# A change to a kernel

A Trainium2 kernel in raw Bass. Each change is traced through the code before it is run; then its result is given, and at the end why.

## The reference

~~~python
import numpy as np
import jax
import jax.numpy as jnp
def _softmax(x, axis=-1):
    return jax.nn.softmax(x, axis=axis)
def _gelu(x):
    return jax.nn.gelu(x, approximate=True)
def _silu(x):
    return jax.nn.silu(x)
def _sigmoid(x):
    return jax.nn.sigmoid(x)
def _layernorm(x, axis=-1, eps=1e-05):
    m = jnp.mean(x, axis=axis, keepdims=True)
    v = jnp.var(x, axis=axis, keepdims=True)
    return (x - m) / jnp.sqrt(v + eps)
def _scatter_add(tgt, idx, src, axis=0):
    return tgt.at[idx].add(src)
def _segment_sum(src, seg, n):
    return jax.ops.segment_sum(src, seg, n)
kernel_name = 'mk_adaln_d1_jaxref_r8_2eb056'
def setup_inputs(seed: int=0):
    np.random.seed(seed)
    _w = jnp.asarray
    def _L0_attn_setup():
        import math
        import jax, jax.numpy as jnp
        import numpy as np
        D_MODEL = 128
        N_HEADS = 16
        D_K = D_MODEL // N_HEADS
        D_C = 32
        B, S = (2, 256)
        key = jax.random.key(seed)
        ks = jax.random.split(key, 7)
        sd = lambda fan_in: 1.0 / math.sqrt(fan_in)
        return {'x': jax.random.normal(ks[0], (B, S, D_MODEL), dtype=jnp.float32), 'W_dq': jax.random.uniform(ks[1], (D_MODEL, D_C), minval=-sd(D_MODEL), maxval=sd(D_MODEL), dtype=jnp.float32), 'W_uq': jax.random.uniform(ks[2], (D_C, N_HEADS * D_K), minval=-sd(D_C), maxval=sd(D_C), dtype=jnp.float32), 'W_dkv': jax.random.uniform(ks[3], (D_MODEL, D_C), minval=-sd(D_MODEL), maxval=sd(D_MODEL), dtype=jnp.float32), 'W_uk': jax.random.uniform(ks[4], (D_C, N_HEADS * D_K), minval=-sd(D_C), maxval=sd(D_C), dtype=jnp.float32), 'W_uv': jax.random.uniform(ks[5], (D_C, N_HEADS * D_K), minval=-sd(D_C), maxval=sd(D_C), dtype=jnp.float32), 'W_o': jax.random.uniform(ks[6], (N_HEADS * D_K, D_MODEL), minval=-sd(N_HEADS * D_K), maxval=sd(N_HEADS * D_K), dtype=jnp.float32)}
    _L0_attn_in = _L0_attn_setup()
    def _L0_ffn_setup():
        import jax, jax.numpy as jnp
        import numpy as np
        B, T, C = (2, 64, 128)
        I = 512
        E = 8
        K = 2
        key = jax.random.key(seed)
        ks = jax.random.split(key, 8)
        s = 0.02
        return {'x': jax.random.normal(ks[0], (B, T, C), jnp.float32), 'Wr1': jax.random.normal(ks[1], (C, C // 4), jnp.float32) * s, 'br1': jnp.zeros((C // 4,), jnp.float32), 'Wr2': jax.random.normal(ks[2], (C // 4, E), jnp.float32) * s, 'br2': jnp.zeros((E,), jnp.float32), 'Ws1': jax.random.normal(ks[3], (C, I), jnp.float32) * s, 'bs1': jnp.zeros((I,), jnp.float32), 'Ws2': jax.random.normal(ks[4], (I, C), jnp.float32) * s, 'bs2': jnp.zeros((C,), jnp.float32), 'We1': jax.random.normal(ks[5], (E, C, I), jnp.float32) * s, 'be1': jnp.zeros((E, I), jnp.float32), 'We2': jax.random.normal(ks[6], (E, I, C), jnp.float32) * s, 'be2': jnp.zeros((E, C), jnp.float32)}
    _L0_ffn_in = _L0_ffn_setup()
    _L0_c = _w((lambda *s: np.random.randn(*s).astype(np.float32) * 0.05)(2, 128))
    _L0_wmod = _w((lambda *s: np.random.randn(*s).astype(np.float32) * 0.05)(128, 6 * 128) * 128 ** (-0.5))
    _d = {'L0_attn_x': _L0_attn_in['x'], 'L0_attn_W_dq': _L0_attn_in['W_dq'], 'L0_attn_W_uq': _L0_attn_in['W_uq'], 'L0_attn_W_dkv': _L0_attn_in['W_dkv'], 'L0_attn_W_uk': _L0_attn_in['W_uk'], 'L0_attn_W_uv': _L0_attn_in['W_uv'], 'L0_attn_W_o': _L0_attn_in['W_o'], 'L0_ffn_Wr1': _L0_ffn_in['Wr1'], 'L0_ffn_br1': _L0_ffn_in['br1'], 'L0_ffn_Wr2': _L0_ffn_in['Wr2'], 'L0_ffn_br2': _L0_ffn_in['br2'], 'L0_ffn_Ws1': _L0_ffn_in['Ws1'], 'L0_ffn_bs1': _L0_ffn_in['bs1'], 'L0_ffn_Ws2': _L0_ffn_in['Ws2'], 'L0_ffn_bs2': _L0_ffn_in['bs2'], 'L0_ffn_We1': _L0_ffn_in['We1'], 'L0_ffn_be1': _L0_ffn_in['be1'], 'L0_ffn_We2': _L0_ffn_in['We2'], 'L0_ffn_be2': _L0_ffn_in['be2'], 'L0_c': _L0_c, 'L0_wmod': _L0_wmod}
    _x0 = _d['L0_attn_x']
    _d['L0_attn_x'] = jax.random.normal(jax.random.fold_in(jax.random.key(seed), 1), (2, 1024, 128), dtype=_x0.dtype)
    del _x0
    return _d
def reference(L0_attn_x, L0_attn_W_dq, L0_attn_W_uq, L0_attn_W_dkv, L0_attn_W_uk, L0_attn_W_uv, L0_attn_W_o, L0_ffn_Wr1, L0_ffn_br1, L0_ffn_Wr2, L0_ffn_br2, L0_ffn_Ws1, L0_ffn_bs1, L0_ffn_Ws2, L0_ffn_bs2, L0_ffn_We1, L0_ffn_be1, L0_ffn_We2, L0_ffn_be2, L0_c, L0_wmod):
    def _L0_attn_ref(x, W_dq, W_uq, W_dkv, W_uk, W_uv, W_o):
        import math
        import jax, jax.numpy as jnp
        import numpy as np
        D_MODEL = 128
        N_HEADS = 16
        D_K = D_MODEL // N_HEADS
        D_C = 32
        B, S = (2, 256)
        Bx, Sx, _ = x.shape
        c_q = x @ W_dq
        Q = (c_q @ W_uq).reshape(Bx, Sx, N_HEADS, D_K)
        c_kv = x @ W_dkv
        K = (c_kv @ W_uk).reshape(Bx, Sx, N_HEADS, D_K)
        V = (c_kv @ W_uv).reshape(Bx, Sx, N_HEADS, D_K)
        scores = jnp.einsum('bqhd,bkhd->bhqk', Q, K) / math.sqrt(D_K)
        causal = jnp.tril(jnp.ones((Sx, Sx), dtype=bool))
        scores = jnp.where(causal, scores, -jnp.inf)
        attn = jax.nn.softmax(scores, axis=-1)
        out = jnp.einsum('bhqk,bkhd->bqhd', attn, V).reshape(Bx, Sx, N_HEADS * D_K)
        return out @ W_o
    def _L0_ffn_ref(x, Wr1, br1, Wr2, br2, Ws1, bs1, Ws2, bs2, We1, be1, We2, be2):
        import jax, jax.numpy as jnp
        import numpy as np
        B, T, C = (2, 64, 128)
        I = 512
        E = 8
        K = 2
        Bb, Tt, Cc = x.shape
        xf = x.reshape(-1, Cc)
        logits = jax.nn.relu(xf @ Wr1 + br1) @ Wr2 + br2
        gates = jax.nn.softmax(logits, axis=-1)
        tg, ti = jax.lax.top_k(gates, K)
        tg = jax.nn.softmax(tg / K, axis=-1)
        out = jax.nn.silu(xf @ Ws1 + bs1) @ Ws2 + bs2
        for e in range(E):
            h = jax.nn.silu(xf @ We1[e] + be1[e]) @ We2[e] + be2[e]
            w = jnp.sum(tg * (ti == e), axis=-1)
            out = out + w[:, None] * h
        return out.reshape(Bb, Tt, Cc)
    x = L0_attn_x
    mod = (_silu(L0_c) @ L0_wmod).reshape(L0_c.shape[0], 6, 1, -1)
    sa, ca, ga, sb, cb, gb = (mod[:, 0], mod[:, 1], mod[:, 2], mod[:, 3], mod[:, 4], mod[:, 5])
    ga = (2 * (ga >= 0) - 1) * jnp.maximum(jnp.abs(ga), 0.25)
    gb = (2 * (gb >= 0) - 1) * jnp.maximum(jnp.abs(gb), 0.25)
    h = _layernorm(x, axis=-1) * (1 + ca) + sa
    x = x + ga * _L0_attn_ref(h, L0_attn_W_dq, L0_attn_W_uq, L0_attn_W_dkv, L0_attn_W_uk, L0_attn_W_uv, L0_attn_W_o)
    h = _layernorm(x, axis=-1) * (1 + cb) + sb
    x = x + gb * _L0_ffn_ref(h, L0_ffn_Wr1, L0_ffn_br1, L0_ffn_Wr2, L0_ffn_br2, L0_ffn_Ws1, L0_ffn_bs1, L0_ffn_Ws2, L0_ffn_bs2, L0_ffn_We1, L0_ffn_be1, L0_ffn_We2, L0_ffn_be2)
    return x
_drawn_inputs = setup_inputs
def setup_inputs(seed=0):
    import zlib
    import numpy as np
    out = dict(_drawn_inputs(seed))
    spreads = {'L0_ffn_br1': (0.0, 2.0),
     'L0_ffn_br2': (0.0, 2.0),
     'L0_ffn_bs1': (0.0, 2.0),
     'L0_ffn_bs2': (0.0, 2.0),
     'L0_ffn_be1': (0.0, 2.0),
     'L0_ffn_be2': (0.0, 2.0)}
    factors = {'L0_attn_W_dq': 8.0,
     'L0_attn_W_uq': 8.0,
     'L0_attn_W_dkv': 8.0,
     'L0_attn_W_uk': 8.0,
     'L0_attn_W_uv': 8.0,
     'L0_attn_W_o': 8.0,
     'L0_ffn_Wr1': 31.125,
     'L0_ffn_Wr2': 15.67,
     'L0_ffn_Ws1': 26.184,
     'L0_ffn_Ws2': 17.798,
     'L0_ffn_We1': 25.163,
     'L0_ffn_We2': 18.665}
    for name, (base, spread) in spreads.items():
        noise = np.random.default_rng([zlib.crc32(name.encode()), seed]).standard_normal(out[name].shape)
        drawn = base * np.exp(spread * noise) if base else spread * noise
        out[name] = jnp.asarray(drawn.astype(out[name].dtype))
    for name, factor in factors.items():
        out[name] = (out[name] * factor).astype(out[name].dtype)
    return out
~~~

## The kernel

This version passes the check below. Parts that the changes do not touch are left out, as marked.

~~~python
from contextlib import ExitStack
import concourse.bass as bass
from concourse import mybir
ALU = mybir.AluOpType
ACT = mybir.ActivationFunctionType
AX_X = mybir.AxisListType.X
F32 = mybir.dt.float32
BF16 = mybir.dt.bfloat16
U32 = mybir.dt.uint32
I32 = mybir.dt.int32
P = 128
LOWEST = -3.0e38
ONES2 = 1.0019378662109375
EPS = 1e-5
HQ = 4
DK = 8
VW = 32
CROSS = 72
HALF = 512
QW = HQ * HALF
NBUF = 5
# ... lines 22 to 40 left out
MAXU = max_units()
SCORE = score_units()
# ... lines 43 to 71 left out
ROUTED = 39
# ... lines 73 to 79 left out
SEND_LAG, SEND_EVERY = 3, 4
NORM_AT = 6
VALUES_AT = 13
HI_AT, RES_AT, MID_AT, LOW_AT = 2, 3, 6, 7
def attention_order(tasks):
# ... lines 85 to 102 left out
    for _ in range(AHEAD):
# ... lines 104 to 108 left out
        for _ in range(3 if g < CATCH_UP else 1):
# ... lines 110 to 130 left out
    for i in range(ROUTED):
# ... lines 132 to 140 left out
        if i == ROUTED - 4:
# ... lines 142 to 144 left out
def unit_banks(units, turned_out):
    last_of, held, prior = {}, [], []
    last, chain, ring = False, 0, 0
    after = units.index(turned_out)
    lent = None
    for a, (kind, t, k) in enumerate(units):
# ... lines 151 to 156 left out
        elif a > after:
# ... lines 158 to 170 left out
def adaln_layer(nc, x, cT, wmod, wdqT, wdkvT, wuq, wuk, wuv, wo, wr1, br1, wr2, br2,
                ws1, ws2, bs2, we1, we2, be2, b1T, out):
    B, S, C = x.shape
    assert (B, S, C) == (2, 1024, 128)
    NT = B * S // P
    NE = we1.shape[0]
    FF = ws1.shape[1]
    NF = FF // P
# ... lines 179 to 197 left out
    RING = 3
# ... lines 199 to 202 left out
    SPARE = ROUTED - SLOTS * 2 // P
# ... lines 204 to 208 left out
    with ExitStack() as ctx:
        def sb(name, shape, dt):
            return ctx.enter_context(nc.sbuf_tensor(name, shape, dt))
        def sem(name):
            return ctx.enter_context(nc.semaphore(name))
        sc = ctx.enter_context(nc.psum_tensor("sc", [P, RING, 512], F32))
        mx = ctx.enter_context(nc.psum_tensor("mx", [P, RING, 512], F32))
        oacc = ctx.enter_context(nc.psum_tensor("oacc", [P, 2, 512], F32))
        aux = mx[:, 1:3, :]
        bank = [sc[:, 0, :], sc[:, 1, :], sc[:, 2, :], mx[:, 0, :]]
        unit = [(mx[:, 0, :], mx[:, 1, :], mx[:, 2, :], sc[:, 2, :], oacc[:, 0, :])[b] for b in HELD]
# ... lines 220 to 233 left out
        b1_sb = sb("b1_sb", [P, (NE + 1) * NF], F32)
        ident = sb("ident", [P, P], F32)
        identb = sb("identb", [P, P], BF16)
        after = sb("after", [P, HQ, P], BF16)
# ... lines 238 to 255 left out
        parts = sb("parts", [P, 2, 3, NT * P], BF16)
# ... lines 257 to 259 left out
        pr = sb("pr", [P, NBUF, HQ, HALF], F32)
# ... lines 261 to 273 left out
        ones3 = pr[0:3, NBUF - 1, 0, 0:HALF // 2].bitcast(BF16)
        aT = [hT[:, 1024:1536], hT[:, 1536:2048], hT[:, 1536:2048], osb[:, 0, :]]
        sT = [[pr[:, c, f, :] for f in range(NF)] for c in range(4)]
        weights = S3[:, 0:2, :, :].rearrange("p s a n -> p (s a n)").bitcast(F32).rearrange("p (e n) -> p e n", e=NE)
        free = parts[:, :, :, :].rearrange("p a b n -> p (a b n)")
        yk = free[:, 0:4 * NT * C].bitcast(F32).rearrange("p (n k c) -> p n k c", k=2, c=C)
# ... lines 280 to 282 left out
        xrow = sb("xrow", [P, XR, ROWW], F32)
        xTg = sb("xTg", [P, 2, C], F32)
        yout = attn
        junk = valt[:, :, :].rearrange("p n c -> p (n c)")[:, 0:(NE + SPARE) * ROWW].rearrange("p (r c) -> p r c", c=ROWW)
        junki = junk.bitcast(I32)
        rowsk = free[:, 0:2 * 16 * ROWW].bitcast(F32).rearrange("p (g n k c) -> p g n k c", g=2, n=4, k=2)
# ... lines 289 to 294 stand in the diff
        lg = sb("lg", [P, NT, NE], F32)
        gt = sb("gt", [P, NT, NE], F32)
        pg = sb("pg", [P, NT, 2], F32)
        gsm = sb("gsm", [P, NT], F32)
        top = sb("top", [P, NT, 8], F32)
        topi = sb("topi", [P, NT, 8], U32)
        topf = sb("topf", [P, NT, 2], F32)
        tw = sb("tw", [P, NT, 2], F32)
# ... lines 303 to 323 left out
        tile_i = sb("tile_i", [P, ROUTED], I32)
        tile_r = sb("tile_r", [P, ROUTED], I32)
        rowz = sb("rowz", [P, NE], I32)
        idle = sb("idle", [P, 256], F32)
        bcur = sb("bcur", [P, FREE, NF], F32)
        turned = sb("turned", [P, 2], F32)
        sh_up = sb("sh_up", [P, FF], F32)
        sh_dn = sb("sh_dn", [P, NF, C], F32)
# ... lines 332 to 336 left out
        names = """x_in0 x_in1 x_in2 x_in3 c_in wm_in0 wm_in1 wq_in wo_in w2_in k_out q_out parts_out0 parts_out1 ones_out first_in0 first_in1 s_in0 s_in1 s_in2 negrow y_out ew_in
            rows_in0 rows_in1 rows_in2 rows_in3 rows_in4 rows_in5 rows_in6 rows_in7 rows_in8 rows_in9 rows_in10 rows_in11 rows_in12 rows_in13 rows_in14 rows_in15
            y_stored0 y_stored1 y_stored2 y_stored3 y_stored4 y_stored5 y_stored6 y_stored7 y_stored8 y_stored9 y_stored10 y_stored11 y_stored12 y_stored13 y_stored14 y_stored15 y0_ready
            blank_ready filled rowz_ready x3_ready sent0 sent1 sent2 sent3 rowi_ready list_ready tile_ready
            shift_ready yk_in0 yk_in1 yk_in2 yk_in3 bg_ready chosen_ready rowmod_ready h2_ready
            xt_ready xt_done up_w down_w hid_ready y_done
            const_ready pad_ready chain_v chain_p chain_a cs_ready csb_ready comp_ready wqkv_ready mod_ready mod_done r1b_ready ones_ready
            var_ready std_ready xn_ready xT_ready hT_ready qk_ready hi_ready r1_ready mid_ready lo_ready
# ... lines 345 to 351 stand in the diff
        s_in = [s[f"s_in{k}"] for k in range(3)]
        rows_in = [s[f"rows_in{k}"] for k in range(XR)]
        sent = [s[f"sent{k}"] for k in range(4)]
        y_stored = [s[f"y_stored{k}"] for k in range(ROWS)]
        yk_in = [s[f"yk_in{k}"] for k in range(4)]
# ... lines 357 to 361 left out
        def freed(x):
            return (s["act_free"] if x in ON_ACT else s["aux_free"], FREED[x])
# ... lines 364 to 368 left out
        def _(sp):
# ... lines 370 to 415 left out
            def load(t):
                r3, b, _ = place_of(t)
# ... lines 418 to 423 left out
            def neg_rows(t, c):
                r3, _, _ = place_of(t)
# ... lines 426 to 456 left out
            for f in range(NF):
# ... lines 458 to 480 left out
            for i in range(FIRST_TILE[2], ROUTED):
                load_rows(i)
            for j in range(ROWS):
                sp.wait_ge(y_stored[j], 16 * len(range(j, ROUTED, ROWS)))
            for g in range(4):
                sp.dma_start(yk[:, 4 * g:4 * g + 4, :, :],
                             yd[0:2 * TOK, :].rearrange("(p n k) c -> p n k c", n=NT, k=2)[:, 4 * g:4 * g + 4, :, :]
                             ).then_inc(yk_in[g], 16)
# ... lines 489 to 494 left out
        def _(pool):
            link = [0]
            def chained(ins):
                link[0] += 1
                ins.then_inc(s["chain_p"], 1)
                pool.wait_ge(s["chain_p"], link[0])
            chained(pool.memset(ident[:, :], 0.0))
            chained(pool.affine_select(out=ident[:, :], in_=ident[:, :], compare_op=ALU.not_equal, fill=1.0,
                                       base=0, pattern=[[-1, P]], channel_multiplier=1))
            pool.tensor_copy(identb[:, :], ident[:, :]).then_inc(s["const_ready"], 1)
# ... lines 505 to 508 left out
            pool.affine_select(out=later[:, HALF - P:HALF], in_=later[:, HALF - P:HALF], compare_op=ALU.is_ge,
                               fill=LOWEST, base=0, pattern=[[-1, P]], channel_multiplier=1).then_inc(s["const_ready"], 1)
# ... lines 511 to 559 left out
            def values(t):
                _, b, u = place_of(t)
# ... lines 562 to 581 left out
            def second_normal(n):
                pool.tensor_scalar(xn[:, n, :], x_sb[:, n, :], mv[:, n, 0:1], rst[:, n:n + 1], ALU.subtract,
                                   ALU.mult).then_inc(s["xn2_ready"], 1)
            def scaled_rows(g):
                own = rowsk[:, g % 2, :, :, :]
                pool.wait_ge(s["rowm_ready"], 1)
# ... lines 588 to 597 left out
            def first_rows(g):
                own = rowsk[:, g % 2, :, :, :]
                pool.tensor_tensor(own[:, :, 0, 0:C], own[:, :, 0, 0:C],
                                   rowm[:, 0, g // 2:g // 2 + 1, :].broadcast_to([P, 4, C]), ALU.add).then_inc(s["h2_ready"], 1)
# ... lines 602 to 605 left out
            def add_bias(g):
                b = g // 2
                tiles = slice(4 * g, 4 * g + 4)
                pool.tensor_tensor(x_sb[:, tiles, :], x_sb[:, tiles, :],
                                   bg[:, b:b + 1, :].broadcast_to([P, 4, C]), ALU.add).then_inc(s["x3_ready"], 1)
# ... lines 611 to 621 left out
            split = []
            norms = []
            turned_rows = 0
            for kind, t, k in ORDER:
# ... lines 626 to 642 left out
                elif kind == "score":
# ... lines 644 to 663 left out
                    for n, step in split:
# ... lines 665 to 668 left out
                    split = [(n, step + 1) for n, step in split if step < LOW_AT]
# ... lines 670 to 673 left out
                elif kind == "pf" and t < 2:
                    first = max([at + SEND_LAG] + [x[0] + SEND_EVERY for x in sends])
                    sends += [(first + SEND_EVERY * m, (t, m // 2, m % 2)) for m in range(8)]
# ... lines 677 to 682 left out
                elif kind == "tail":
                    for _ in range(min(2, len(sends))):
# ... lines 685 to 687 left out
        def _(act):
# ... lines 689 to 697 left out
            def h_out(g):
# ... lines 699 to 701 left out
                act.activation(hT[:, 512 * g:512 * g + 512], bank[g % 2], ACT.Identity,
                               bias=modT[:, 0, g // 2:g // 2 + 1],
                               scale=scl[:, 0, g // 2:g // 2 + 1]).then_inc(s["hT_ready"], 1)
            def hi(n):
# ... lines 706 to 710 left out
                act.activation(parts[:, kq, 0, b * S + 512 * half:b * S + 512 * half + 512],
                               qk_bank[n % 3] if n < 4 else raw[n % 4], ACT.Copy).then_inc(s["hi_ready"], 1)
            def mid(n):
# ... lines 714 to 718 left out
                act.activation(parts[:, kq, 1, b * S + 512 * half:b * S + 512 * half + 512], r1[:, n % 2, :] if n < 4 else raw[n % 4],
                               ACT.Copy).then_inc(s["mid_ready"], 1)
            def v_out(g):
                act.wait_ge(s["v_ready"], g + 1)
                act.activation(
                    valt[:, 4 * g:4 * g + 4, :], bank[g].rearrange("p (n c) -> p n c", n=4),
                    ACT.Copy).then_inc(s["v_done"], 1)
# ... lines 726 to 740 left out
            def normalise(n):
                act.activation(xn[:, n, :], x_sb[:, n, :], ACT.Identity, bias=shift[:, n:n + 1], scale=rst[:, n:n + 1]
# ... lines 743 to 748 left out
            def exps(t, k):
                c, j, h, n, q0, w, _ = SCORE[k]
# ... lines 751 to 757 left out
                act.activation(pr[:, group % NBUF, h:h + n, at:at + w], src, ACT.Exp,
                               scale=float(DK) ** -0.5).then_inc(s["exp_done"], 1)
            def o_out(t, c):
# ... lines 761 to 763 left out
                for cols in ([slice(0, 256), slice(256, 512)] if (t, c) == (T - 1, 1) else [slice(0, 512)]):
                    act.activation(osb[:, c, cols], oacc[:, c, cols], ACT.Copy).then_inc(s["o_done"], 1)
            def raw_out(n, a):
                act.wait_ge(s["aux_ready"], a + 1)
                act.activation(raw[n % 4], unit[a], ACT.Copy).then_inc(s["act_free"], 1)
            def value_out(g, a):
                act.wait_ge(s["aux_ready"], a + 1)
                act.activation(valt[:, 4 * g:4 * g + 4, :], unit[a].rearrange("p (n c) -> p n c", n=4),
                               ACT.Copy).then_inc(s["act_free"], 1)
            def attn_turned(g, h, a):
                n, w = span(g, h)
                act.wait_ge(s["aux_ready"], a + 1)
                act.activation(aT[g][:, P * n - 512 * g:P * (n + w) - 512 * g], unit[a][:, 0:P * w],
                               ACT.Copy).then_inc(s["act_free"], 1)
            def hidden_turned(g, h, a):
# ... lines 779 to 781 left out
                act.activation(h2T[:, P * n:P * (n + w)], unit[a][:, 0:P * w], ACT.Identity,
                               bias=modT[:, 3, g // 2:g // 2 + 1],
                               scale=scl[:, 1, g // 2:g // 2 + 1]).then_inc(s["act_free"], 1)
            def router_relu(g, h, a):
# ... lines 786 to 788 left out
                act.activation(r1T[0:32, P * n:P * (n + w)], unit[a][0:32, 0:P * w], ACT.Relu,
                               bias=br1_sb[:, 0:1]).then_inc(s["act_free"], 1)
            shared_bias = b1_sb[:, NF * NE:NF * NE + NF]
            def up_silu(c, f, a):
                act.wait_ge(s["aux_ready"], a + 1)
                act.activation(sT[c][f], unit[a], ACT.Silu, bias=shared_bias[:, f:f + 1]).then_inc(s["act_free"], 1)
            def x_copy(i):
                act.wait_ge(s["xt_ready"], i + 1)
                act.activation(xTg[:, i % 2, :], mx[:, 1, 0:P], ACT.Copy).then_inc(s["xt_done"], 1)
            def silu_tile(i):
                act.wait_ge(s["up_ready"], i + 1)
                if i >= 2:
                    act.wait_ge(s["dn_ready"], i - 1)
# ... lines 802 to 808 stand in the diff
                if kind == "score":
                    exps(t, k)
                    for n, step in split:
                        if step == HI_AT:
                            hi(n)
                        elif step == MID_AT:
                            mid(n)
                    split = [(n, step + 1) for n, step in split if step < MID_AT]
# ... lines 817 to 819 left out
                elif kind == "proj":
                    raw_out(t, PLACE[kind, t, k])
                    split.append((t, 0))
# ... lines 823 to 838 left out
                elif kind == "begin":
# ... lines 840 to 842 left out
                    act.activation(turned[:, 0:1], ident[:, 0:1], ACT.Silu)
                elif kind == "first":
                    silu_tile(0)
                    x_copy(1)
                elif kind == "head":
                    if t + 2 < ROUTED:
                        x_copy(t + 2)
                    if t + 1 < ROUTED:
                        silu_tile(t + 1)
            act.wait_ge(s["gs_ready"], 1)
            act.activation(gt[:, :, :], gt[:, :, :], ACT.Exp).then_inc(s["gx_ready"], 1)
            act.activation(tw[:, :, 1], tw[:, :, 0], ACT.Exp).then_inc(s["gx_ready"], 1)
# ... lines 855 to 863 stand in the diff
        def _(dve):
            link = [0]
            def chained(ins):
                link[0] += 1
                ins.then_inc(s["chain_v"], 1)
                dve.wait_ge(s["chain_v"], link[0])
            def tile_stats(n):
                dve.bn_stats(stats[:, n, :], x_sb[:, n, :])
            def rstd(ns, wait):
                dve.wait_ge(*wait)
                chained(dve.reciprocal(rst[:, ns], std[:, ns]))
                chained(dve.tensor_tensor(nwt[:, ns], rst[:, ns], rst[:, ns], ALU.mult))
                chained(dve.tensor_tensor(nwt[:, ns], nwt[:, ns], var[:, ns], ALU.mult))
                chained(dve.scalar_tensor_tensor(out=nwt[:, ns], in0=nwt[:, ns], scalar=-0.5, in1=half3[:, ns],
                                                 op0=ALU.mult, op1=ALU.add))
                chained(dve.tensor_tensor(rst[:, ns], rst[:, ns], nwt[:, ns], ALU.mult))
            def aggregate(ns, done):
# ... lines 881 to 887 left out
                dve.tensor_tensor(var[:, ns[0]:ns[-1] + 1], mv[:, ns[0]:ns[-1] + 1, 1], eps[:, ns[0]:ns[-1] + 1],
                                  ALU.add).then_inc(done, 1)
            def normalise(n, done):
                dve.tensor_scalar(xn[:, n, :], x_sb[:, n, :], mv[:, n, 0:1], rst[:, n:n + 1], ALU.subtract,
                                  ALU.mult).then_inc(done, 1)
# ... lines 893 to 909 left out
            dve.tensor_scalar(scl[:, 0, :], modT[:, 1, :], 1.0, None, ALU.add).then_inc(s["mod_done"], 1)
# ... lines 911 to 927 left out
            dve.scalar_tensor_tensor(out=shift[:, STATS[2]], in0=mv[:, STATS[2], 0], scalar=-1.0, in1=rst[:, STATS[2]],
                                     op0=ALU.mult, op1=ALU.mult).then_inc(s["shift_ready"], 1)
            def mod_out(a):
                dve.wait_ge(s["aux_ready"], a + 1)
                chained(dve.tensor_copy(modT[:, 2:6, :], unit[a][:, 0:4 * B].rearrange("p (j b) -> p j b", b=B)))
                dve.tensor_scalar(scl[:, 1, :], modT[:, 4, :], 1.0, None, ALU.add).then_inc(s["aux_free"], 1)
# ... lines 934 to 936 left out
            def gates_out(a):
# ... lines 938 to 940 left out
                chained(dve.tensor_scalar(gsgn, gps, 0.0, 2.0, ALU.is_ge, ALU.mult))
                chained(dve.tensor_scalar(gsgn, gsgn, -1.0, None, ALU.add))
                chained(dve.tensor_tensor(gabs, gps, gsgn, ALU.mult))
                dve.scalar_tensor_tensor(out=gB[:, :, :, :], in0=gabs, scalar=0.25, in1=gsgn,
                                         op0=ALU.max, op1=ALU.mult).then_inc(s["aux_free"], 1)
                dve.wait_ge(*freed(("gates", 0, 0)))
                dve.wait_ge(s["wo_in"], 16)
                for b in range(B):
                    ins = dve.tensor_tensor(wog[:, b, :], wo_sb[:, :], gB[:, 0, b, :], ALU.mult)
                ins.then_inc(s["wog_ready"], 1)
                dve.wait_ge(s["w2_in"], 16 * 9)
                dve.tensor_tensor(bg[:, :, :], gB[:, 1, :, :], bs2_sb[:, :].unsqueeze(1).broadcast_to([P, B, C]),
                                  ALU.mult).then_inc(s["bg_ready"], 1)
            def rowmod_out(a):
# ... lines 955 to 959 left out
                dve.tensor_scalar(rowm[:, 1], mod[:, 1], 1.0, None, ALU.add).then_inc(s["aux_free"], 1)
                dve.wait_ge(*freed(("rowmod", 0, 0)))
                dve.sem_inc(s["rowm_ready"], 1)
# ... lines 963 to 965 left out
            def second_x(g, h, a):
                n, w = span(g, h)
                dve.wait_ge(s["aux_ready"], a + 1)
                dve.tensor_tensor(x_sb[:, n:n + w, :], unit[a][:, 0:P * w].rearrange("p (n c) -> p n c", n=w),
                                  x_sb[:, n:n + w, :], ALU.add).then_inc(s["aux_free"], 1)
# ... lines 971 to 976 left out
            def second_var(g):
# ... lines 978 to 981 left out
                dve.tensor_tensor(var[:, ns], mv[:, ns, 1], eps[:, ns], ALU.add).then_inc(s["var2_ready"], 1)
            def second_rstd(g, rounds=3):
                ns = slice(4 * g, 4 * g + 4)
                if rounds > 1:
                    dve.wait_ge(s["var2_ready"], g + 1)
                    chained(dve.tensor_scalar(rst[:, ns].bitcast(I32), var[:, ns].bitcast(I32), -0.5, float(0x5F3759DF),
                                              ALU.mult, ALU.add))
                for _ in range(rounds):
                    chained(dve.scalar_tensor_tensor(out=nwt[:, ns], in0=rst[:, ns], scalar=-0.5, in1=rst[:, ns],
                                                     op0=ALU.mult, op1=ALU.mult))
                    chained(dve.tensor_tensor(nwt[:, ns], nwt[:, ns], var[:, ns], ALU.mult))
                    chained(dve.scalar_tensor_tensor(out=rst[:, ns], in0=nwt[:, ns], scalar=1.5, in1=rst[:, ns],
                                                     op0=ALU.add, op1=ALU.mult))
# ... lines 995 to 998 left out
            def hidden_turned(g, a):
                dve.wait_ge(s["aux_ready"], a + 1)
                dve.tensor_scalar(h2T[:, 512 * g:512 * g + 512], unit[a], scl[:, 1, g // 2:g // 2 + 1],
                                  modT[:, 3, g // 2:g // 2 + 1], ALU.mult, ALU.add).then_inc(s["aux_free"], 1)
            def router_relu(g, h, a):
# ... lines 1004 to 1006 left out
                dve.tensor_scalar(r1T[0:32, P * n:P * (n + w)], unit[a][0:32, 0:P * w], br1_sb[:, 0:1], 0.0,
                                  ALU.add, ALU.max).then_inc(s["aux_free"], 1)
# ... lines 1009 to 1023 left out
            def max_unit(t, k, a):
                c, i, h, n, _, w, diagonal, place = MAXU[k]
# ... lines 1026 to 1053 left out
            def part_out(t, c, i, w, a):
                _, b, u = place_of(t)
# ... lines 1056 to 1059 left out
                dve.tensor_tensor(dst.rearrange("p i (h c) -> p i h c", h=HQ), ps[:, :, :, 0:DK],
                                  rden[:, c, i:i + w, :].unsqueeze(3).broadcast_to([P, w, HQ, DK]),
                                  ALU.mult).then_inc(s["aux_free"], 1)
            def choose(g):
# ... lines 1064 to 1068 left out
                dve.tensor_tensor(chosen[:, NE:].rearrange("p (n e) -> p n e", e=NE), sel[:, g, 0], sel[:, g, 1],
                                  ALU.add).then_inc(s["chosen_ready"], 1)
            def slots_of(g, a):
# ... lines 1072 to 1077 left out
                dve.tensor_tensor(carry[:, :], carry[:, :], pfx[:, 4, :], ALU.add).then_inc(s["aux_free"], 1)
# ... lines 1079 to 1082 left out
                dve.scalar_tensor_tensor(out=rowi[:, g], in0=rows, scalar=0.0, in1=rows, op0=ALU.mult,
                                         op1=ALU.add).then_inc(s["rowi_ready"], 1)
# ... lines 1085 to 1087 left out
            def tile_list(p, part):
# ... lines 1089 to 1101 left out
                elif part == 2:
# ... lines 1103 to 1105 left out
                    chained(dve.scalar_tensor_tensor(out=tile_q[:, 0:n], in0=tile_q[:, 0:n], scalar=at_e[:, 0:1],
                                                     in1=numt[:, 0:n], op0=ALU.add, op1=ALU.add))
                    dve.tensor_scalar(tile_r[:, at:at + n], tile_q[:, 0:n], float(P), None,
                                      ALU.mult).then_inc(s["list_ready"], 1)
                else:
                    chained(dve.tensor_reduce(tile_e[:, 0:n], past[:, 0:n, :], AX_X, ALU.add))
                    chained(dve.tensor_scalar(tile_i[:, at:at + n], tile_e[:, 0:n], float(NE - 1), None, ALU.min))
                    if p < 2:
                        chained(dve.tensor_tensor(took_e[:, :], more_e[:, :], ends_e[:, :], ALU.subtract))
                        chained(dve.tensor_scalar(took_e[:, :], took_e[:, :], float(n), 0.0, ALU.add, ALU.max))
                        chained(dve.tensor_tensor(took_e[:, :], took_e[:, :], more_e[:, :], ALU.min))
                        chained(dve.tensor_tensor(at_e[:, 0:NE], at_e[:, 0:NE], took_e[:, :], ALU.add))
            def shared_out(c, a):
                gate = gB[:, 1, c // 2:c // 2 + 1, :].broadcast_to([P, 4, C])
                tiles = slice(4 * c, 4 * c + 4)
                dve.wait_ge(s["aux_ready"], a + 1)
                dve.tensor_tensor(acc[:, tiles, :], unit[a].rearrange("p (n c) -> p n c", n=4), gate,
                                  ALU.mult).then_inc(s["aux_free"], 1)
                dve.wait_ge(*freed(("down", c, 3)))
                dve.wait_ge(s["x3_ready"], c + 1)
                dve.tensor_tensor(acc[:, tiles, :], acc[:, tiles, :], x_sb[:, tiles, :], ALU.add).then_inc(s["acc_done"], 1)
            def expert(i):
                return dve.value_load(tile_i[0:1, i:i + 1], min_val=0, max_val=NE - 1)
            def up_copy(i):
                if i == 0:
                    dve.wait_ge(s["ew_in"], 16 * (NF + 1))
# ... lines 1132 to 1134 left out
                if i >= FREE:
                    dve.wait_ge(s["hid_ready"], i - FREE + 1)
                dve.tensor_copy(wcur[:, i % 2:i % 2 + 1, 0:FF], weights[:, bass.ds(experts[i], 1), 0:FF])
                dve.tensor_copy(bcur[:, i % FREE, :], b1_sb[:, bass.ds(experts[i] * NF, NF)]).then_inc(s["up_w"], 1)
# ... lines 1139 to 1143 left out
            def y_out(i):
# ... lines 1145 to 1147 left out
                dve.tensor_tensor(yst[:, i % ROWS:i % ROWS + 1, :], oacc[:, i % 2:i % 2 + 1, 0:P],
                                  be2_sb[:, bass.ds(experts[i], 1), :], ALU.add).then_inc(s["y_done"], 1)
            def gate_sums():
                chained(dve.tensor_tensor(gt[:, :, :], lg[:, :, :], top[:, :, 0:1].broadcast_to([P, NT, NE]), ALU.subtract))
                dve.tensor_tensor(tw[:, :, 0], top[:, :, 1], top[:, :, 0], ALU.subtract).then_inc(s["gs_ready"], 1)
# ... lines 1153 to 1156 left out
            for kind, t, k in ORDER:
# ... lines 1158 to 1233 left out
                elif kind == "first":
# ... lines 1235 to 1239 left out
                elif kind == "head":
                    if t + 2 < ROUTED:
                        experts.append(expert(t + 2))
                        up_copy(t + 2)
                    if t + 1 < ROUTED:
# ... lines 1245 to 1252 left out
            chained(dve.tensor_reduce(gsm[:, :], gt[:, :, :], AX_X, ALU.add))
            chained(dve.reciprocal(gsm[:, :], gsm[:, :]))
            dve.scalar_tensor_tensor(out=pg[:, :, 1], in0=tw[:, :, 1], scalar=-1.0, in1=gsm[:, :],
                                     op0=ALU.add, op1=ALU.mult).then_inc(s["gs_ready"], 1)
            dve.wait_ge(s["gx_ready"], 3)
            dve.tensor_scalar(tw[:, :, 0], pg[:, :, 0], 0.5, 0.5, ALU.mult, ALU.add)
            chained(dve.tensor_scalar(tw[:, :, 1], pg[:, :, 0], -0.5, 0.5, ALU.mult, ALU.add))
# ... lines 1260 to 1273 stand in the diff
            def warm(n):
                for _ in range(n):
                    pe.matmul(mx[:, 0, :], identb[:, :], after[:, :, :].rearrange("p h n -> p (h n)"), start=True,
                              stop=True)
            pe.wait_ge(s["const_ready"], 2)
# ... lines 1279 to 1290 left out
            def x_turn(g):
                if g >= 2:
                    pe.wait_ge(s["v_done"], g - 1)
                for i in range(4):
                    n = 4 * g + i
                    pe.wait_ge(s["xn_ready"], n + 1)
                    ins = pe.transpose(bank[g % 2][:, P * i:P * i + P], xn[:, n, :], ident[:, :])
# ... lines 1298 to 1353 left out
            def max_scores(t, k, a):
                c, i, h0, n, k0, w, diagonal, _ = MAXU[k]
                r3, _, _ = place_of(t)
# ... lines 1357 to 1363 left out
                for m in range(n):
                    q = QW * (i // 4) + HALF * (h0 + m) + P * (i % 4)
                    kk = S * (h0 + m) + k0
                    ins = pe.matmul(dst[:, w * m:w * m + w], S3[0:CROSS, r3, 1, q:q + P],
                                    S3[0:CROSS, r3, 0, kk:kk + w], start=(m == 0), stop=True,
                                    skip_group_check=(m > 0))
                ins.then_inc(s["aux_ready"], 1)
            def turn_max(t, c, a):
                pe.wait_ge(s["neg3_ready"], 2 * t + c + 1)
                ring_free(a)
                pe.transpose(unit[a][0:3 * HQ * 4, 0:64].bitcast(BF16),
                             neg3[:, c, :, :].rearrange("p a c -> p (a c)"), identb[:, :]).then_inc(s["aux_ready"], 1)
            def score_unit(t, k):
                c, j, h0, n, q0, w, diagonal = SCORE[k]
                r3, _, _ = place_of(t)
# ... lines 1379 to 1390 left out
                for m in range(n):
                    kk = S * (h0 + m) + P * j
                    q = QW * c + HALF * (h0 + m) + q0 - HALF * c
                    ins = pe.matmul(dst[:, w * m:w * m + w], S3[0:CROSS + 3, r3, 0, kk:kk + P],
                                    S3[0:CROSS + 3, r3, 1, q:q + w], start=(m == 0), stop=True,
                                    skip_group_check=(m > 0))
                if diagonal:
                    ins = pe.matmul(dst[:, 0:n * w].rearrange("p (h n) -> p h n", h=n)[:, :, 0:P], identb[:, :],
                                    after[:, 0:n, :], start=False, stop=True, skip_group_check=True)
                ins.then_inc(s["score_ready"], 1)
            def weigh(t, k):
# ... lines 1402 to 1411 left out
                for h in range(HQ):
                    ins = pe.matmul(oacc[VW * h:VW * h + VW, c, at:HALF], vb[:, t % 2, j, h, :],
                                    pr[:, group % NBUF, h, at:HALF], start=(j == 0), stop=(j == 4 * c + 3))
                ins.then_inc(s["pv_done"], 1)
            def turn_out(t, c, a):
                pe.wait_ge(s["o_done"], 2 * t + c + 1)
                ring_free(a)
                for i in range(4):
                    ins = pe.transpose(unit[a][:, P * i:P * i + P], osb[:, c, P * i:P * i + P], ident[:, :])
                ins.then_inc(s["aux_ready"], 1)
            def turn_half(h, a):
# ... lines 1423 to 1425 left out
                for i in range(2):
                    at = P * (2 * h + i)
                    ins = pe.transpose(unit[a][:, P * i:P * i + P], osb[:, 1, at:at + P], ident[:, :])
# ... lines 1429 to 1436 left out
            def attn_turn(g, h, a):
# ... lines 1438 to 1440 left out
                for i in range(w):
                    ins = pe.transpose(unit[a][:, P * i:P * i + P], attn[:, n + i, :], ident[:, :])
# ... lines 1443 to 1453 left out
            def x2_turn(g, h, a):
                n0, w = span(g, h)
                ring_free(a)
                for i in range(w):
                    n = n0 + i
                    pe.wait_ge(s["xn2_ready"], n + 1)
                    ins = pe.transpose(unit[a][:, P * i:P * i + P], xn[:, n, :], ident[:, :])
# ... lines 1461 to 1485 left out
            def down(c, i):
                a = PLACE["down", c, 3]
                if i == 0:
                    pe.wait_ge(*freed(("up", c, NF - 1)))
                    ring_free(a)
                for f in range(NF):
                    first = i == 0 and f == 0
                    ins = pe.matmul(unit[a][:, P * i:P * i + P], sT[c][f][:, P * i:P * i + P], sh_dn[:, f, :],
                                    start=first, stop=True, skip_group_check=not first)
                if i == 3:
                    ins.then_inc(s["aux_ready"], 1)
            def prefix(g, a):
# ... lines 1498 to 1501 left out
                pe.matmul(pfx[:, 0:4 * NE], upper[:, :], chosen[:, NE:], start=False, stop=True, skip_group_check=True)
                for d in range(2, 5):
                    ins = pe.matmul(pfx[:, NE * d:], ones[:, :], chosen[:, NE:NE * (6 - d)], start=False,
                                    stop=True, skip_group_check=True)
                ins.then_inc(s["aux_ready"], 1)
            def turn_rows(i):
# ... lines 1508 to 1512 left out
                pe.transpose(mx[:, 1, 0:P], xrow[:, i % XR, 0:C], ident[:, :]).then_inc(s["xt_ready"], 1)
            def up_tile(i):
                pe.wait_ge(s["xt_done"], i + 1)
                pe.wait_ge(s["up_w"], i + 1)
                if i >= 2:
                    pe.wait_ge(s["hid_ready"], i - 1)
                for f in range(NF):
                    ins = pe.matmul(sc[:, i % 2, P * f:P * f + P], wcur[:, i % 2, P * f:P * f + P], xTg[:, i % 2, :],
                                    start=True, stop=True)
                ins.then_inc(s["up_ready"], 1)
            def down_tile(i):
                pe.wait_ge(s["hid_ready"], i + 1)
                pe.wait_ge(s["down_w"], i + 1)
                if i == 0:
                    pe.wait_ge(s["o_done"], 2 * T + 1)
# ... lines 1528 to 1533 stand in the diff
            def fill(dst, n):
                for _ in range(n):
                    pe.matmul(dst, identb[:, :], parts[:, 0, 0, 0:HALF], start=True, stop=True)
            pe.wait_ge(s["mod_done"], 1)
            pe.wait_ge(s["r1_ready"], 4)
            for kind, t, k in ORDER:
                a = PLACE.get((kind, t, k))
                if kind == "max":
                    max_scores(t, k, a)
                    if t == 0 and k < AHEAD:
                        fill(sc[:, 2, :], 2)
# ... lines 1545 to 1556 left out
                elif kind == "score":
                    score_unit(t, k)
                    if t == 0 and k < CATCH_UP:
                        fill(oacc[:, 1, :], 1)
# ... lines 1561 to 1584 left out
                elif kind == "first":
                    up_tile(0)
                    turn_rows(1)
                elif kind == "head":
                    if t + 2 < ROUTED:
                        turn_rows(t + 2)
                    if t + 1 < ROUTED:
                        up_tile(t + 1)
                elif kind == "tail":
# ... lines 1594 to 1599 stand in the diff
    from concourse import mybir as _mybir
    from concourse.bass_utils import run_bass_kernel_spmd as _run
    a = {k.replace("L0_", ""): _np.asarray(v) for k, v in inputs.items()}
    row = lambda v: v.reshape(1, -1)
    NE, F = a["ffn_be1"].shape
# ... lines 1605 to 1623 left out
~~~

## The check

Each version is built for the chip and then run in the instruction-level simulator with its race detector on. The run must end, and the outputs must be finite and agree with the reference within bounds. A version can fail by a data race, a semaphore race, a deadlock, NaN or inf, wrong values, a read of memory that it has not written, or a refusal by the build. The simulator fills memory that was never written with NaN and refuses most reads of bytes that still belong to an earlier tile.

## Change 1, to the kernel above

~~~diff
--- before.py
+++ after.py
@@ -289,6 +289,8 @@
         rowski = free[:, 0:2 * 16 * ROWW].bitcast(I32).rearrange("p (g n k c) -> p g n k c", g=2, n=4, k=2)
         wcur = vb[:, :, :, :, :].rearrange("p a j h c -> p a (j h c)")
         hid = pr[:, 4, 0:2, :]
+        scales = pr[:, 0, :, :].rearrange("p h (m c) -> p (h m) c", c=P).rearrange("p (g n k) c -> p g n k c", g=4, n=2)
+        summed = [(sc[:, 2, :], mx[:, 0, :])[g % 2][:, 2 * P * (g // 2):2 * P * (g // 2) + 2 * P] for g in range(4)]
         h2T = hT
         r1T = free[0:33, 8192:8192 + 2 * NT * P].bitcast(F32)
         rowm = free[:, 6400:6400 + 4 * B * C].bitcast(F32).rearrange("p (k b c) -> p k b c", k=2, b=B)
@@ -345,7 +347,7 @@
             v_ready v_done aux_ready aux_free negm_ready neg3_ready score_ready exp_done
             vb_ready pv_done o_done var2_ready
             xn2_ready gx_ready up_ready dn_ready acc_done y_ready wog_ready
-            act_free rowm_ready gs_ready""".split()
+            act_free rowm_ready gs_ready scale0_ready scale1_ready sum_ready""".split()
         s = {n: sem(n) for n in names}
         x_in = [s[f"x_in{k}"] for k in range(4)]
         parts_out = [s["parts_out0"], s["parts_out1"]]
@@ -802,7 +804,8 @@
                 for f in range(NF):
                     ins = act.activation(hid[:, i % 2, P * f:P * f + P], sc[:, i % 2, P * f:P * f + P], ACT.Silu,
                                          bias=bcur[:, i % FREE, f:f + 1])
-                ins.then_inc(s["hid_ready"], 1)
+                    if i == ROUTED - 1 or f == NF - 1:
+                        ins.then_inc(s["hid_ready"], 1)
             weighed = []
             split = []
             for kind, t, k in ORDER:
@@ -855,9 +858,15 @@
             act.wait_ge(s["gs_ready"], 2)
             act.activation(pg[:, :, 0], pg[:, :, 1], ACT.Tanh, scale=-0.25).then_inc(s["gx_ready"], 1)
             act.wait_ge(s["gs_ready"], 3)
+            act.wait_ge(s["acc_done"], 4)
+            for g in range(4):
+                for n in range(2):
+                    ins = act.activation(scales[:, g, n, 0, :], ident[:, :], ACT.Copy,
+                                         scale=tw[:, 4 * g + 2 + n, 0:1])
+                ins.then_inc(s["scale0_ready"], 1)
             for g in range(4):
                 act.wait_ge(yk_in[g], 16)
-                for n in range(4 * g, 4 * g + 4):
+                for n in range(4 * g, 4 * g + 2):
                     act.activation(yk[:, n, 0, :], yk[:, n, 0, :], ACT.Copy,
                                    scale=tw[:, n, 0:1]).then_inc(s["y0_ready"], 1)
         @block.vector
@@ -1260,14 +1269,22 @@
             dve.sem_inc(s["gs_ready"], 1)
             dve.wait_ge(s["acc_done"], 4)
             for g in range(4):
+                for n in range(2):
+                    ins = dve.tensor_scalar(scales[:, g, n, 1, :], ident[:, :], tw[:, 4 * g + 2 + n, 1:2], None, ALU.mult)
+                ins.then_inc(s["scale1_ready"], 1)
+            for g in range(4):
                 tiles = slice(4 * g, 4 * g + 4)
                 gate = gB[:, 1, g // 2:g // 2 + 1, :].broadcast_to([P, 4, C])
-                for n in range(4 * g, 4 * g + 4):
-                    dve.wait_ge(s["y0_ready"], n + 1)
-                    ins = dve.scalar_tensor_tensor(out=yk[:, n, 0, :], in0=yk[:, n, 1, :], scalar=tw[:, n, 1:2],
-                                                   in1=yk[:, n, 0, :], op0=ALU.mult, op1=ALU.add)
+                for n in range(2):
+                    dve.wait_ge(s["y0_ready"], 2 * g + n + 1)
+                    ins = dve.scalar_tensor_tensor(out=yk[:, 4 * g + n, 0, :], in0=yk[:, 4 * g + n, 1, :],
+                                                   scalar=tw[:, 4 * g + n, 1:2], in1=yk[:, 4 * g + n, 0, :],
+                                                   op0=ALU.mult, op1=ALU.add)
                 chained(ins)
-                chained(dve.tensor_tensor(yk[:, tiles, 0, :], yk[:, tiles, 0, :], gate, ALU.mult))
+                dve.tensor_tensor(yk[:, 4 * g:4 * g + 2, 0, :], yk[:, 4 * g:4 * g + 2, 0, :], gate[:, 0:2, :], ALU.mult)
+                dve.wait_ge(s["sum_ready"], g + 1)
+                chained(dve.tensor_tensor(yk[:, 4 * g + 2:4 * g + 4, 0, :], summed[g].rearrange("p (n c) -> p n c", n=2),
+                                          gate[:, 2:4, :], ALU.mult))
                 dve.tensor_tensor(yout[:, tiles, :], yk[:, tiles, 0, :], acc[:, tiles, :], ALU.add).then_inc(s["y_ready"], 1)
         @block.tensor
         def _(pe):
@@ -1528,6 +1545,8 @@
                 if i >= 2:
                     pe.wait_ge(s["y_done"], i - 1)
                 for f in range(NF):
+                    if i == ROUTED - 1 and f:
+                        pe.wait_ge(s["hid_ready"], i + 1 + f)
                     ins = pe.matmul(oacc[:, i % 2, 0:P], hid[:, i % 2, P * f:P * f + P],
                                     wcur[:, i % 2, FF + C * f:FF + C * f + C], start=(f == 0), stop=(f == NF - 1))
                 ins.then_inc(s["dn_ready"], 1)
@@ -1594,6 +1613,20 @@
                     down_tile(t)
                 elif kind == "out":
                     turn_out(t, k, a)
+            def weighted_sums(g):
+                pe.wait_ge(s["scale0_ready"], g + 1)
+                pe.wait_ge(s["scale1_ready"], g + 1)
+                pe.wait_ge(yk_in[g], 16)
+                for n in range(2):
+                    for k in range(2):
+                        first = n == 0 and k == 0
+                        ins = pe.matmul(summed[g][:, P * n:P * n + P], scales[:, g, n, k, :], yk[:, 4 * g + 2 + n, k, :],
+                                        start=first, stop=True, skip_group_check=not first)
+                ins.then_inc(s["sum_ready"], 1)
+            pe.wait_ge(s["acc_done"], 4)
+            fill(sc[:, 0, :], 24)
+            for g in range(4):
+                weighted_sums(g)
 def kernel(**inputs):
     import numpy as _np
     import concourse.bacc as _bacc
~~~

### Trace

1. The hunks, in order.
 - Buffers: `scales` is a view of `pr[:, 0]` cut into g=4, n=2, k=2 blocks of 128 fp32. `summed` is four 256-column views of banks `sc[:, 2, :]` and `mx[:, 0, :]`.
 - Names: semaphores `scale0_ready`, `scale1_ready`, `sum_ready`.
 - ACT `silu_tile`: `hid_ready` now rises once per `f` for tile 38.
 - ACT tail: waits `acc_done` 4, writes the k=0 scales, and scales only two tiles per group of `yk`.
 - DVE tail: writes the k=1 scales, combines two tiles itself, takes two from `summed[g]`.
 - PE `down_tile`: extra `hid_ready` waits for tile 38.
 - PE tail: `weighted_sums`, preceded by `fill(sc[:, 0, :], 24)`.

2. Does the split `hid_ready` count come out? Tiles 0 to 37 add one each, giving 38. Tile 38 adds at f=0, 1, 2, 3, giving 39, 40, 41, 42. `down_tile(38)` first waits `i + 1` = 39, then `i + 1 + f` = 40, 41, 42. Other waits, `i - 1` in `up_tile` and `i - FREE + 1` in `up_copy`, stay at or below 38 and keep their meaning. Every increment comes from ACT, a strict FIFO, so each value names one activation. The count closes.

3. Is `pr[:, 0]` free when the scales are written? `sT[0][f]` is `pr[:, 0, f, :]`, read by PE in `down(0, i)`. `shared_out` increments `acc_done` only after DVE waited for the `aux_ready` that ends that matmul group. Both writers wait for `acc_done` 4. `hid` is `pr[:, 4, 0:2, :]`, another slot. Shape: 4 x 512 = 16 blocks of 128 = 4 x 2 x 2. The slot is free.

4. Are the scale factors ready? For g=0 ACT reads `tw[:, 2, 0:1]` and `tw[:, 3, 0:1]`, for g=3 tiles 14 and 15. ACT holds `gs_ready` 3, which DVE raises after the chained write of `tw[:, :, 1]`, itself behind the write of `tw[:, :, 0]` on the same FIFO. `ident` was finished before the first `const_ready`, which PE awaited long before any `aux_ready` that DVE and ACT have waited on. The matmul computes `lhsT.T @ rhs`, and a diagonal `lhsT` scales each row by its own weight, so the two k terms add up to the wanted sum in fp32.

5. Do the accumulation flags hold? In `weighted_sums(0)` the first matmul has `start=True` into columns 0:128 of `sc` bank 2, clearing the bank's bits. k=1 adds there; n=1, k=0 finds clear bits in columns 128:256 and overwrites; n=1, k=1 adds. For g=2 the first matmul clears the whole bank's bits again, but g=0 is complete, and the Trainium skill's PSUM page says only bits are cleared, not data. The values are right.

6. Is bank reuse ordered? g=0 and g=2 share `sc` bank 2; g=1 and g=3 share `mx` bank 0. PE at g=2 waits `scale0_ready` 3, `scale1_ready` 3 and `yk_in[2]` 16. DVE reads `summed[0]` after `sum_ready` 1 and raises `chain_v`, then `y_ready`; PE waits on neither. So PE may write columns 256:512 while DVE reads columns 0:256 of the same bank and quadrants. The Trainium skill, PSUM page, says such a pair collides even at disjoint columns. This is a possible collision whose timing depends on the DMA arrivals.

7. Do `yk` accesses in the tail conflict? PE reads `yk[:, 4g+2..4g+3, k]` after `yk_in[g]`. DVE overwrites k=0 of those tiles only after `sum_ready` g+1. ACT writes tiles 4g and 4g+1 only. `y0_ready` totals 2 per group, and DVE waits `2 * g + n + 1`: 1, 2 at g=0 and 7, 8 at g=3. Those close.

8. What does `fill(sc[:, 0, :], 24)` touch? Its destination, `sc` bank 0, was last read by the activations of tile 38, and PE has waited for `hid_ready` 42, so the write is free. Its moving operand is `parts[:, 0, 0, 0:HALF]`, in bytes 0 to 1023 of each partition of `parts`. `free` flattens `parts`, so that is `free[:, 0:512]`. `yk` is `free[:, 0:4 * NT * C]` = `free[:, 0:8192]` seen as fp32 [16, 2, 128]; its first 256 floats are those same 1024 bytes, namely `yk[:, 0, 0, :]` and `yk[:, 0, 1, :]`.

9. Who writes those bytes, and is the fill ordered with it? The sync queue waits `y_stored[j]` for all row slots, then issues the load of group 0 into `yk[:, 0:4, :, :]`, raising `yk_in[0]`. Tile 38's store follows `y_done`, which follows `dn_ready` of `down_tile(38)`. The fill is issued on PE after `down_tile(38)`, with only `acc_done` 4 waited on. No increment by the fill feeds the sync queue, and the fill does not wait for `yk_in[0]`; that wait comes later, inside `weighted_sums(0)`. The DMA write and the 24 reads are thus unordered in both directions.

10. Does a later write meet it too? ACT writes `yk[:, 0, 0, :]` after `yk_in[0]` 16 and `scale0_ready`; it has no wait on PE's fill either. DVE's write of tile 0 waits on `y0_ready` alone and is likewise unordered against the fill. The fill's product in `sc` bank 0 is never consumed, so the sums themselves do not depend on the bytes; stray bf16 patterns from fp32 data could be NaN there, but reach no output.

11. Weighing. The fill's read of `yk`'s first kilobyte against the group 0 load is missing an ordering edge on every schedule, and it comes before the bank reuse of step 6, which is itself unordered but at disjoint columns. Both are of the same kind. Counts, slots and arithmetic hold. The forecast is a data race, first at `parts[:, 0, 0, 0:HALF]` against the load that raises `yk_in[0]`.

Verdict before the run: it fails with a data race (chance of passing: 6 in 100).

### Result

The version produced NaN or inf.

~~~text
NonfiniteError: parts has 113 nan elements, 0.17242431640625%
~~~

## Trying a fix

The message names `parts`. Dividing 113 by 0.17242431640625 % gives 65536, which is 128 x 512: exactly the operand `parts[:, 0, 0, 0:HALF]` of `fill`. Step 8 maps those bytes to `yk[:, 0, 0:2, :]`, fp32 rows that the group 0 load brings in. Read as bf16, a low half has an all-ones exponent about once in 256: some 128 NaN among 32768. Step 10 saw the patterns but wrongly let them pass as unconsumed; the check refuses the operand. The line that sets it off is `fill(sc[:, 0, :], 24)`, since the earlier calls read real bf16 parts. The repair needs a bf16 operand that no load overwrites: `warm` reads `identb` and `after`, and writes `mx` bank 0, which `weighted_sums(1)` clears later. Step 6's collision is separate but real, so `weighted_sums(g)` must also await `y_ready` of group g-2.

~~~diff
--- before.py
+++ after.py
@@ -1615,4 +1615,6 @@
                     turn_out(t, k, a)
             def weighted_sums(g):
+                if g >= 2:
+                    pe.wait_ge(s["y_ready"], g - 1)
                 pe.wait_ge(s["scale0_ready"], g + 1)
                 pe.wait_ge(s["scale1_ready"], g + 1)
@@ -1625,5 +1627,5 @@
                 ins.then_inc(s["sum_ready"], 1)
             pe.wait_ge(s["acc_done"], 4)
-            fill(sc[:, 0, :], 24)
+            warm(24)
             for g in range(4):
                 weighted_sums(g)
~~~

The tail no longer reads `parts`, so both the NaN operand and the unordered read against the load vanish. The new destination, `mx` bank 0, must have no late reader. The wait for `y_ready` 1 at g=2 needs only `sum_ready` 1, already given by g=0, and g=3 needs `sum_ready` 2, so no cycle arises. A fault among left-out lines remains possible, but passing looks likely. Chance of passing: 85 in 100.

The patched version passed the check.

The run confirms both edits together, on the simulator and not on a chip; it proves neither alone. The patch cures the NaN operand and gives up overlap of `weighted_sums(2)` with DVE's group 0 and of `weighted_sums(3)` with its group 1. "must also await" is too strong: separate banks would do. "needs only `sum_ready` 1" omits `y0_ready`; no cycle follows. "The tail no longer reads `parts`" holds for the dummy matmul alone: `weighted_sums` still reads `yk`, a view of `parts`, as fp32 and after `yk_in[g]`. That `mx` bank 0 has no late reader rests on left-out lines.

## Why change 1 failed

The rule comes from the check: a NaN in a matmul's operand fails the run, although the product is discarded. Whether the words read were old `rowsk` data or freshly loaded `yk` data the message does not say. Before the change the printed `fill` calls stood at `t == 0`, after `pe.wait_ge(s["r1_ready"], 4)`, when `parts` held bf16 values.

On a chip `sc` bank 0 is not read afterwards in the printed code, so this NaN reaches no output.

The trace in hindsight. Step 10 had the cause and dropped it: "stray bf16 patterns from fp32 data could be NaN there, but reach no output". It assumed that only outputs count. The views of `free` and the bf16 operand of `fill` made NaN nearly certain before the run for fp32 data with varied low halves. Step 11 then forecast a data race instead. It also called the two overlaps "of the same kind", but one is a read and a write of the same SBUF bytes and the other a PSUM bank collision at disjoint columns.

Step 9's missing order between the `fill` reads and the load that raises `yk_in[0]` stands in the code, but the message reports no race. The patched version's `warm` does not read `parts`, which removes that overlap as well.

Step 6's bank reuse is a second fault in the printed lines: PE could write `summed[2]` or `summed[3]` into a bank that DVE was still reading, and the Trainium skill's PSUM page counts disjoint columns as a collision. No run failed on it. The patched version closes it with the wait for `y_ready`.

To carry over. When a matmul is added in a later phase, even one whose product is discarded, check what its operands' bytes hold by then and under which dtype: fp32 data read as bf16 can contain NaN patterns, which this check rejects even when the product is discarded.
